# A change to a kernel

A Trainium2 kernel in Tile for eight cores. Each change is traced through the code before it is run; then its result is given, and at the end why.

## The inputs

From the reference program:

~~~python
kernel_name = 'mk_seq_preln_d1_jaxref_r4_71c0b6'
~~~

The reference program's inputs, by name, type and shape, before any split over the cores:

~~~text
L0_attn_X: bfloat16 [8, 512, 256]
L0_attn_Wq: bfloat16 [256, 1024]
L0_attn_Wk: bfloat16 [256, 256]
L0_attn_Wv: bfloat16 [256, 256]
L0_attn_Wo: bfloat16 [1024, 256]
L0_ffn_ln1_g: bfloat16 [256]
L0_ffn_ln1_b: bfloat16 [256]
L0_ffn_w1: bfloat16 [1024, 256]
L0_ffn_b1: bfloat16 [1024]
L0_ffn_ln2_g: bfloat16 [1024]
L0_ffn_ln2_b: bfloat16 [1024]
L0_ffn_w2: bfloat16 [256, 1024]
L0_ffn_b2: bfloat16 [256]
~~~

## The kernel

This version passes the check below.

~~~python
from contextlib import ExitStack
import ml_dtypes
import numpy as np
import concourse.bass as bass
from concourse import mybir
from concourse.libnrt import PhysicalAddress, get_dma_mask_from_physical, logical_to_physical_core_id
BF = mybir.dt.bfloat16
F32 = mybir.dt.float32
ALU = mybir.AluOpType
ACT = mybir.ActivationFunctionType
AX = mybir.AxisListType
ET = mybir.EngineType
NT = 7
QW = 55
KW = 122
EPS = 1e-5
BIG = 1e30
def input_shard_spec():
    return {"L0_attn_X": (("core_a", "core_b", "hbm"), None, None)}
def bcast(ap, dims):
    return bass.AP(tensor=ap.tensor, offset=ap.offset, ap=[ap.ap[0]] + dims)
def kernel(tc, ins, outs):
    nc = tc.nc
    x = ins["L0_attn_X"]
    out = outs[0]
    q = np.arange(64)[:, None]
    k = np.arange(128)[None, :]
    ok0 = k <= q
    ok1 = (k <= q + 64) & ((k < 4) | (k >= q + 1))
    j = k - 4
    ok2 = (j < 0) | ((q <= j) & (j <= q + 63))
    ml = np.stack([np.where(o, 0.0, -BIG) for o in (ok0, ok1, ok2)], 1)
    ml = np.concatenate([ml, ml], 0).astype(ml_dtypes.bfloat16)
    qq = np.arange(512)[:, None]
    kk_ = np.arange(512)[None, :]
    mf = np.where((kk_ <= qq) & ((kk_ < 4) | (kk_ >= qq - 63)), 0.0, -3e38).astype(ml_dtypes.bfloat16)
    ident_d = nc.inline_tensor(np.eye(128).astype(ml_dtypes.bfloat16), name="ident_c")
    ml_d = nc.inline_tensor(ml.reshape(128, 384), name="maskl_c")
    mf_d = nc.inline_tensor(mf, name="maskf_c")
    with (
        tc.sbuf_pool(name="const", bufs=1) as cp,
        tc.sbuf_pool(name="work", bufs=2) as wp,
        tc.psum_pool(name="psum", bufs=1) as pp,
        ExitStack() as es,
    ):
        xt = cp.tile([128, 4, 256], BF, name="xt")
        xv = x[0].rearrange("(i p) d -> p i d", p=128)
        nc.sync.dma_start(out=xt[:, 0:2, :], in_=xv[:, 0:2, :])
        nc.scalar.dma_start(out=xt[:, 2:4, :], in_=xv[:, 2:4, :])
        ident = cp.tile([128, 128], BF, name="ident")
        nc.scalar.dma_start(out=ident[:], in_=ident_d[:, :])
        wk = cp.tile([128, 2, 256], BF, name="wk")
        wv = cp.tile([128, 2, 256], BF, name="wv")
        wq = cp.tile([128, 2, 1024], BF, name="wq")
        nc.scalar.dma_start(out=wk[:], in_=ins["L0_attn_Wk"].rearrange("(k p) n -> p k n", p=128))
        wqv = ins["L0_attn_Wq"].rearrange("(k p) (cc half c d) -> k cc half p c d", p=128, cc=2, half=2, c=4)
        wqd = wq[:].rearrange("p k (cc c half d) -> k cc half p c d", cc=2, half=2, c=4)
        for cc in range(2):
            for half in range(2):
                for kk in range(2):
                    nc.sync.dma_start(out=wqd[kk, cc, half], in_=wqv[kk, cc, half])
        nc.scalar.dma_start(out=wv[:], in_=ins["L0_attn_Wv"].rearrange("(k p) n -> p k n", p=128))
        maskl = cp.tile([128, 3, 128], BF, name="maskl")
        nc.sync.dma_start(out=maskl[:].rearrange("p a b -> p (a b)"), in_=ml_d[:, :])
        pid = nc.gpsimd.partition_id()
        own = cp.tile([128, 512], BF, name="own")
        og = cp.tile([128, 1], BF, name="og")
        nc.gpsimd.dma_start(out=own[:, 0:256], in_=ins["L0_ffn_w1"][bass.ds(pid * 128, 128), :])
        nc.gpsimd.dma_start(
            out=own[:, 256:512].rearrange("p (c h) -> p c h", c=2),
            in_=ins["L0_ffn_w2"].rearrange("(c p) h -> p c h", p=128)[:, :, bass.ds(pid * 128, 128)],
        )
        vecs = cp.tile([32, 128], BF, name="vecs")
        nc.vector.memset(vecs[:], 0.0)
        for name, r0, n in (
            ("ln1_g", 0, 2),
            ("ln1_b", 2, 2),
            ("b1", 4, 8),
            ("ln2_g", 12, 8),
            ("ln2_b", 20, 8),
        ):
            nc.sync.dma_start(
                out=vecs[r0 : r0 + n, :],
                in_=ins["L0_ffn_" + name].rearrange("(n p) -> n p", p=128),
            )
        b2row = cp.tile([1, 256], BF, name="b2row")
        nc.sync.dma_start(out=b2row[:], in_=ins["L0_ffn_b2"].rearrange("(o n) -> o n", o=1))
        wo = cp.tile([128, 8, 256], BF, name="wo")
        wov = ins["L0_attn_Wo"].rearrange("(cc half c d) n -> cc half d c n", cc=2, half=2, c=4, d=64)
        for cc in range(2):
            for half in range(2):
                nc.sync.dma_start(
                    out=wo[half * 64 : half * 64 + 64, cc * 4 : cc * 4 + 4, :], in_=wov[cc, half]
                )
        maskf = cp.tile([128, 4, 512], BF, name="maskf")
        nc.sync.dma_start(out=maskf[:], in_=mf_d.rearrange("(i p) n -> p i n", p=128))
        ones = cp.tile([128, 128], BF, name="ones")
        nc.vector.memset(ones[:], 1.0)
        ones32 = cp.tile([128, 128], F32, name="ones32")
        nc.vector.memset(ones32[:], 1.0)
        mhalf = cp.tile([128, 2], F32, name="mhalf")
        nc.vector.memset(mhalf[:], -0.5)
        xT = cp.tile([128, 2, 520], BF, name="xT")
        qT = cp.tile([128, 8, 520], BF, name="qT")
        kp = cp.tile([128, 2, 520], BF, name="kp")
        v = cp.tile([128, 8, 4, 65], BF, name="v")
        rall = cp.tile([128, 9, 2, 4], F32, name="rall")
        w2g = cp.tile([128, 8, 256], BF, name="w2g")
        for t in (xT[:, :, 512:520], qT[:, :, 512:520], kp[:, :, 512:520]):
            nc.vector.memset(t, 0.0)
        for t in (v[:, :, :, 64:65], rall[:]):
            nc.vector.memset(t, 1.0)
        def warm(n):
            wt = pp.tile([128, 512], F32, name="warm", tag="s", bufs=2)
            for i in range(n):
                nc.tensor.matmul(
                    wt[:], lhsT=ones[:], rhs=bcast(ones[:, 0:1], [[0, 4], [1, 128]]), start=True, stop=True
                )
        wall = cp.tile([128, 8, 768], BF, name="wall")
        mineW = cp.tile([128, 768], BF, name="mineW")
        aall = cp.tile([128, 8, 2], F32, name="aall")
        every = [cp.tile([128, 8, 256], BF, name="every%d" % i) for i in range(4)]
        mine = [cp.tile([128, 256], BF, name="mine%d" % i) for i in range(4)]
        cl = es.enter_context(
            tc.collective(
                replica_groups=[list(range(8))],
                shared_outs=[aall[:], wall[:]] + [e[:] for e in every],
                sems=6,
            )
        )
        st4 = cp.tile([128, 4, 6], F32, name="st4")
        mv4 = cp.tile([128, 4, 2], F32, name="mv4")
        rs4 = cp.tile([128, 4], F32, name="rs4")
        xn = cp.tile([128, 4, 256], BF, name="xn")
        def norm1_stats():
            for i in range(2):
                nc.vector.bn_stats(out=st4[:, i, :], in_=xt[:, i, :])
            for i in range(4):
                nc.vector.bn_aggr(out=mv4[:, i, :], in_=st4[:, i, :])
                if i < 2:
                    nc.vector.bn_stats(out=st4[:, i + 2, :], in_=xt[:, i + 2, :])
                if i % 2 == 1:
                    rs = rs4[:, i - 1 : i + 1]
                    nc.vector.tensor_scalar(
                        out=rs, in0=mv4[:, i - 1 : i + 1, 1], scalar1=EPS, scalar2=None, op0=ALU.add
                    )
                    nc.gpsimd.tensor_tensor(out=rs, in0=rs, in1=mhalf[:], op=ALU.pow)
        def norm1(h):
            pT = pp.tile([128, 2, 256], BF, name="pT", tag="s", bufs=2)
            for e in range(2):
                i = 2 * h + e
                nc.vector.tensor_scalar(
                    out=xn[:, i, :],
                    in0=xt[:, i, :],
                    scalar1=mv4[:, i, 0:1],
                    scalar2=rs4[:, i : i + 1],
                    op0=ALU.subtract,
                    op1=ALU.mult,
                )
                for c in range(2):
                    nc.tensor.transpose(
                        pT[:, c, e * 128 : e * 128 + 128], xn[:, i, c * 128 : c * 128 + 128], ident[:]
                    )
            dst = xT[:, :, h * 256 : h * 256 + 256]
            if h == 0:
                nc.scalar.copy(out=dst, in_=pT[:])
            else:
                nc.vector.tensor_copy(out=dst, in_=pT[:])
        def queries(h, c):
            pq = pp.tile([128, 2, 256], F32, name="pq", tag="o" if h == 0 and c < 4 else "y", bufs=2)
            for e in range(2):
                for kk in range(2):
                    nc.tensor.matmul(
                        pq[:, e, :],
                        lhsT=wq[:, kk, (c + e) * 128 : (c + e) * 128 + 128],
                        rhs=xT[:, kk, h * 256 : h * 256 + 256],
                        start=kk == 0,
                        stop=kk == 1,
                    )
            dst = qT[:, c : c + 2, h * 256 : h * 256 + 256]
            if c % 4 == 0:
                nc.scalar.copy(out=dst, in_=pq[:])
            else:
                nc.vector.tensor_copy(out=dst, in_=pq[:])
        kA = cp.tile([128, 2, NT, KW], BF, name="kA")
        def keys():
            for cc in range(2):
                pk = pp.tile([128, 512], F32, name="pk", tag="s", bufs=2)
                for kk in range(2):
                    nc.tensor.matmul(
                        pk[:],
                        lhsT=wk[:, kk, cc * 128 : cc * 128 + 128],
                        rhs=xT[:, kk, 0:512],
                        start=kk == 0,
                        stop=kk == 1,
                    )
                if cc == 0:
                    nc.scalar.copy(out=kp[:, cc, 0:512], in_=pk[:])
                else:
                    nc.vector.tensor_copy(out=kp[:, cc, 0:512], in_=pk[:])
            for cc in range(2):
                nc.vector.tensor_copy(out=kA[:, cc, :, 0:4], in_=bcast(kp[:, cc, 0:4], [[0, NT], [1, 4]]))
                nc.vector.tensor_copy(
                    out=kA[:, cc, :, 4:KW], in_=bcast(kp[:, cc, 65:66], [[QW, NT], [1, 118]])
                )
        def vals(t2):
            pv = pp.tile([128, 2, 4, 64], F32, name="pv", tag="y" if t2 else "o", bufs=2)
            for e in range(2):
                t = t2 * 2 + e
                off, n = (0, 128) if t == 0 else (6 + t * QW, KW)
                for kk in range(2):
                    nc.tensor.matmul(
                        pv[0:n, e, :, :],
                        lhsT=xT[:, kk, off : off + n],
                        rhs=wv[:, kk, :],
                        start=kk == 0,
                        stop=kk == 1,
                    )
            if t2 == 0:
                nc.scalar.copy(out=v[:, 0, :, 0:64], in_=pv[:, 0, :, :])
                nc.scalar.copy(out=v[0:KW, 1, :, 0:64], in_=pv[0:KW, 1, :, :])
            else:
                nc.scalar.copy(out=v[0:KW, t2 * 2 : t2 * 2 + 2, :, 0:64], in_=pv[0:KW])
            t0 = max(t2 * 2, 1)
            n = t2 * 2 + 2 - t0
            nc.vector.tensor_copy(
                out=v[0:4, t0 : t0 + n, :, 0:64], in_=bcast(v[0:4, 0, :, 0:64], [[0, n], [65, 4], [1, 64]])
            )
        yT = cp.tile([128, 8, 520], BF, name="yT")
        units = [(0, 0, 64, 0, 64), (0, 1, 128, 64, 64)] + [(t, 2, KW, 73 + QW * t, QW) for t in range(1, 8)]
        def scores(ui):
            t, mi, nk, q0, nq = units[ui]
            ps = pp.tile([128, 2, 512], F32, name="ps_s", tag="s", bufs=2)
            for half in range(2):
                hs = slice(half * 64, half * 64 + nq)
                nc.tensor.matmul(
                    ps[0:nk, half, 0 : 8 * nq],
                    lhsT=maskl[hs, mi, 0:nk],
                    rhs=bcast(ident[hs, half * 64 : half * 64 + 1], [[0, 8], [1, nq]]),
                    start=True,
                    stop=False,
                )
            for cc in range(2):
                for half in range(2):
                    hs = slice(half * 64, half * 64 + 64)
                    nc.tensor.matmul(
                        ps[0:nk, half, cc * 4 * nq : (cc + 1) * 4 * nq],
                        lhsT=kp[hs, cc, 0:nk] if t == 0 else kA[hs, cc, t - 1, :],
                        rhs=qT[hs, cc * 4 : cc * 4 + 4, q0 : q0 + nq],
                        start=False,
                        stop=cc == 1,
                    )
            p = wp.tile([128, 2, 512], BF, name="p", bufs=3)
            nc.scalar.activation(
                out=p[0:nk, :, 0 : 8 * nq], in_=ps[0:nk, :, 0 : 8 * nq], func=ACT.Exp, scale=0.125
            )
            return p
        yns = {}
        def values(ui, pm):
            t, mi, nk, q0, nq = units[ui]
            yn = wp.tile([128, 2, 2, 2, 64], BF, name="yn", bufs=4)
            yns[ui] = yn
            for cc in range(2):
                po = pp.tile([128, 2, 2, 65], F32, name="po", tag="o", bufs=2)
                for half in range(2):
                    for hp in range(2):
                        o = cc * 4 * nq + hp * 2 * nq
                        nc.tensor.matmul(
                            po[0 : 2 * nq, hp, half, :],
                            lhsT=pm[0:nk, half, o : o + 2 * nq],
                            rhs=v[0:nk, t, cc * 2 + half, :],
                            start=True,
                            stop=True,
                        )
                r = rall[0 : 2 * nq, ui, cc, :]
                nc.vector.reciprocal(
                    out=r.rearrange("p (a b) -> p a b", a=2), in_=po[0 : 2 * nq, :, :, 64]
                )
                nc.vector.tensor_tensor(
                    out=yn[0 : 2 * nq, cc].rearrange("p a b d -> p (a b) d"),
                    in0=po[0 : 2 * nq].rearrange("p a b d -> p (a b) d")[:, :, 0:64],
                    in1=bcast(r, [[1, 4], [0, 64]]),
                    op=ALU.mult,
                )
        def turn(ui):
            t, mi, nk, q0, nq = units[ui]
            yn = yns[ui]
            py = pp.tile([128, 8 * 64], BF, name="py", tag="y", bufs=2)
            for cc in range(2):
                for hp in range(2):
                    o = (cc * 4 + hp * 2) * nq
                    nc.tensor.transpose(
                        py[:, o : o + 2 * nq],
                        yn[0 : 2 * nq, cc, hp].rearrange("p b d -> p (b d)"),
                        ident[0 : 2 * nq, 0 : 2 * nq],
                    )
            dst = yT[:, :, q0 : q0 + nq]
            pv = py[:, 0 : 8 * nq].rearrange("p (c q) -> p c q", q=nq)
            if ui >= 7:
                nc.vector.tensor_copy(out=dst, in_=pv)
            else:
                nc.scalar.copy(out=dst, in_=pv)
        av = cp.tile([128, 2], F32, name="av")
        vc = cp.tile([128, 32], F32, name="vc")
        vcb = cp.tile([128, 32], BF, name="vcb")
        def ternary_sums():
            asum = cp.tile([128, 2], F32, name="asum")
            junk = cp.tile([128, 512], BF, name="junk")
            for i in range(2):
                fs = slice(i * 256, i * 256 + 256)
                nc.vector.scalar_tensor_tensor(
                    out=junk[:, fs],
                    in0=own[:, fs],
                    scalar=-1.0,
                    in1=own[:, fs],
                    op0=ALU.mult,
                    op1=ALU.max,
                    accum_out=asum[:, i : i + 1],
                )
            cl.remote_dma_broadcast_einops(
                aall[:], asum[:], remote_sem=cl.sems[4], repeat="R p f -> S p R f"
            )
            cl.wait_inc(cl.sems[4], 16, acquire=[aall[:]])
        def ternary_weights():
            pa = pp.tile([128, 8, 2], F32, name="pa", tag="y", bufs=2)
            nc.tensor.matmul(
                pa[:].rearrange("p r w -> p (r w)"),
                lhsT=ones32[:],
                rhs=aall[:].rearrange("p r w -> p (r w)"),
                start=True,
                stop=True,
            )
            thr = cp.tile([128, 4], F32, name="thr")
            nc.vector.tensor_reduce(
                out=av[:], in_=pa[:].rearrange("p r w -> p w r"), axis=AX.X, op=ALU.add
            )
            nc.vector.tensor_scalar(
                out=av[:], in0=av[:], scalar1=1.0 / 262144, scalar2=1e-5, op0=ALU.mult, op1=ALU.max
            )
            nc.vector.tensor_scalar(out=thr[:, 0:2], in0=av[:], scalar1=0.5, scalar2=None, op0=ALU.mult)
            nc.vector.tensor_scalar(out=thr[:, 2:4], in0=av[:], scalar1=-0.5, scalar2=None, op0=ALU.mult)
            lo = cp.tile([128, 512], BF, name="lo")
            hi = cp.tile([128, 512], BF, name="hi")
            hls.extend([lo, hi, thr])
        def ternary_split(i):
            lo, hi, thr = hls
            fs = slice(i * 256, i * 256 + 256)
            nc.gpsimd.tensor_scalar(
                out=lo[:, fs], in0=own[:, fs], scalar1=thr[:, 2 + i : 3 + i], scalar2=None, op0=ALU.is_lt
            )
            nc.gpsimd.tensor_scalar(
                out=hi[:, fs], in0=own[:, fs], scalar1=thr[:, i : i + 1], scalar2=None, op0=ALU.is_gt
            )
            nc.gpsimd.tensor_tensor(out=hi[:, fs], in0=hi[:, fs], in1=lo[:, fs], op=ALU.subtract)
        hls = []
        def ternary_send():
            hi = hls[1]
            pw = pp.tile([128, 512], BF, name="pw", tag="y", bufs=2)
            for c in range(4):
                nc.tensor.transpose(pw[:, c * 128 : c * 128 + 128], hi[:, c * 128 : c * 128 + 128], ident[:])
            nc.scalar.copy(out=mineW[:, 0:512], in_=pw[:])
            ogf = cp.tile([128, 1], F32, name="ogf")
            nc.vector.tensor_copy(out=ogf[:], in_=og[:])
            nc.vector.tensor_scalar(
                out=mineW[:, 512:768], in0=mineW[:, 256:512], scalar1=ogf[:], scalar2=None, op0=ALU.mult
            )
            cl.remote_dma_broadcast_einops(
                wall[:], mineW[:], remote_sem=cl.sems[5], repeat="R p f -> S p R f"
            )
            cl.wait_inc(cl.sems[5], 16, acquire=[wall[:]])
        bfull = cp.tile([128, 256], F32, name="bfull")
        gs = cp.tile([128, 256], F32, name="gs")
        def vectors():
            pvec = pp.tile([128, 32], BF, name="pvec", tag="y", bufs=2)
            nc.tensor.transpose(pvec[:], vecs[:], ident[0:32, 0:32])
            nc.vector.tensor_copy(out=vc[:], in_=pvec[:])
            nc.vector.tensor_copy(out=vcb[:], in_=vc[:])
        def rows():
            pgb = pp.tile([128, 2, 256], F32, name="pgb", tag="s", bufs=2)
            for w in range(2):
                for jj in range(8):
                    nc.tensor.matmul(
                        pgb[:, w, :],
                        lhsT=ones[:] if w == 0 else bcast(vcb[:, 20 + jj : 21 + jj], [[0, 128]]),
                        rhs=wall[:, jj, 512:768] if w == 0 else wall[:, jj, 256:512],
                        start=jj == 0,
                        stop=jj == 7,
                    )
            nc.scalar.activation(out=gs[:], in_=pgb[:, 0, :], func=ACT.Copy, scale=1.0 / 1024)
            nc.scalar.activation(out=bfull[:], in_=pgb[:, 1, :], func=ACT.Copy, scale=av[:, 1:2])
        def center(eng, jjs):
            for jj in jjs:
                eng.tensor_tensor(
                    out=w2g[:, jj, :], in0=wall[:, jj, 512:768], in1=gs[:], op=ALU.subtract
                )
        def rows2():
            pb2 = pp.tile([128, 256], F32, name="pb2", tag="s", bufs=2)
            nc.tensor.matmul(pb2[:], lhsT=ones[0:1, :], rhs=b2row[:], start=True, stop=True)
            nc.vector.tensor_tensor(out=bfull[:], in0=bfull[:], in1=pb2[:], op=ALU.add)
        yT4 = yT[:, :, 0:512].rearrange("p c (i q) -> p c i q", q=128)
        x2 = cp.tile([128, 4, 256], F32, name="x2")
        zz = cp.tile([128, 4, 256], BF, name="zz")
        hT = cp.tile([128, 2, 512], BF, name="hT")
        uT = cp.tile([128, 8, 4, 129], BF, name="uT")
        nc.vector.memset(uT[:, :, :, 128:129], 1.0)
        def project(i):
            po = pp.tile([128, 256], F32, name="pw_o", tag="y" if i in (0, 1) else "s", bufs=2)
            for c in range(8):
                nc.tensor.matmul(
                    po[:], lhsT=yT4[:, c, i, :], rhs=wo[:, c, :], start=c == 0, stop=c == 7
                )
            nc.vector.tensor_tensor(out=x2[:, i, :], in0=po[:], in1=xt[:, i, :], op=ALU.add)
            st = wp.tile([128, 6], F32, name="st", bufs=4)
            mv = wp.tile([128, 2], F32, name="mv", bufs=4)
            rs = wp.tile([128, 1], F32, name="rs", bufs=4)
            nc.vector.bn_stats(out=st[:], in_=x2[:, i, :])
            nc.vector.bn_aggr(out=mv[:], in_=st[:])
            nc.vector.tensor_scalar(
                out=rs[:], in0=mv[:, 1:2], scalar1=1.0 + EPS, scalar2=EPS * EPS, op0=ALU.mult, op1=ALU.add
            )
            nc.gpsimd.tensor_tensor(out=rs[:], in0=rs[:], in1=mhalf[:, 0:1], op=ALU.pow)
            mvs[i] = (mv, rs)
        mvs = {}
        def standard(i):
            mv, rs = mvs[i]
            nc.vector.tensor_scalar(
                out=zz[:, i, :], in0=x2[:, i, :], scalar1=mv[:, 0:1], scalar2=rs[:], op0=ALU.subtract, op1=ALU.mult
            )
        def addb(i):
            nc.gpsimd.tensor_tensor(out=x2[:, i, :], in0=x2[:, i, :], in1=bfull[:], op=ALU.add)
        def turn_hidden(i2):
            pz = pp.tile([128, 2, 256], BF, name="pz", tag="y", bufs=2)
            for e in range(2):
                i = i2 * 2 + e
                for c in range(2):
                    nc.tensor.transpose(
                        pz[:, c, e * 128 : e * 128 + 128], zz[:, i, c * 128 : c * 128 + 128], ident[:]
                    )
            ts = slice(i2 * 256, i2 * 256 + 256)
            for c in range(2):
                nc.vector.tensor_scalar(
                    out=hT[:, c, ts],
                    in0=pz[:, c, :],
                    scalar1=vc[:, c : c + 1],
                    scalar2=vc[:, 2 + c : 3 + c],
                    op0=ALU.mult,
                    op1=ALU.add,
                )
        def hidden(i2, j2s=range(4)):
            ts = slice(i2 * 256, i2 * 256 + 256)
            for j2 in j2s:
                for e in range(2):
                    jj = j2 * 2 + e
                    pu = pp.tile([128, 256], F32, name="pu", tag="oy"[jj % 2], bufs=2)
                    for c in range(2):
                        nc.tensor.matmul(
                            pu[:],
                            lhsT=wall[:, jj, c * 128 : c * 128 + 128],
                            rhs=hT[:, c, ts],
                            start=c == 0,
                            stop=c == 1,
                        )
                    nc.scalar.activation(
                        out=uT[:, jj, i2 * 2 : i2 * 2 + 2, 0:128],
                        in_=pu[:].rearrange("p (e q) -> p e q", e=2),
                        func=ACT.Gelu,
                        scale=av[:, 0:1],
                        bias=vc[:, 4 + jj : 5 + jj],
                    )
        def guard():
            ok = cp.tile([128, 72], F32, name="ok")
            cnt = cp.tile([128, 1], F32, name="cnt")
            rf = rall[:].rearrange("p a b c -> p (a b c)")
            nc.vector.tensor_scalar(out=ok[:], in0=rf, scalar1=1e-30, scalar2=None, op0=ALU.is_gt)
            nc.vector.scalar_tensor_tensor(
                out=ok[:], in0=rf, scalar=1e30, in1=ok[:], op0=ALU.is_lt, op1=ALU.mult, accum_out=cnt[:]
            )
            return cnt
        def verdict(cnt):
            bad = cp.tile([1, 1], mybir.dt.int32, name="bad")
            pc = pp.tile([1, 1], F32, name="pc", tag="s", bufs=2)
            nc.tensor.matmul(pc[:], lhsT=cnt[:], rhs=ones32[:, 0:1], start=True, stop=True)
            nc.vector.tensor_scalar(
                out=bad[:], in0=pc[:], scalar1=128 * 72 - 0.5, scalar2=None, op0=ALU.is_lt
            )
            return bad
        def redo(bad):
            flag = nc.values_load(
                bad[0:1, 0:1], engines=[ET.PE, ET.DVE, ET.Activation, ET.Pool, ET.SP], min_val=0, max_val=1
            )
            with tc.If(flag > 0):
                vp = cp.tile([128, 4, 2, 128], BF, name="vp")
                for t in range(4):
                    pv = pp.tile([128, 256], F32, name="pvf", tag="o", bufs=2)
                    for kk in range(2):
                        nc.tensor.matmul(
                            pv[:],
                            lhsT=xT[:, kk, t * 128 : t * 128 + 128],
                            rhs=wv[:, kk, :],
                            start=kk == 0,
                            stop=kk == 1,
                        )
                    nc.vector.tensor_copy(out=vp[:, t].rearrange("p a b -> p (a b)"), in_=pv[:])
                kf = cp.tile([128, 512], BF, name="kf")
                vf = cp.tile([128, 4, 128], BF, name="vf")
                with tc.For_i(0, 2) as cc:
                    nc.vector.tensor_copy(out=kf[:], in_=kp[:, bass.ds(cc, 1), 0:512])
                    nc.vector.tensor_copy(out=vf[:], in_=vp[:, :, bass.ds(cc, 1), :])
                    with tc.For_i(0, 4) as c4:
                        with tc.For_i(0, 4) as i:
                            exact(kf, vf, cc * 4 + c4, i)
                with tc.For_i(0, 4) as i:
                    project(bass.ds(i, 1))
                    standard(bass.ds(i, 1))
                addb(0)
                turn_hidden(0)
                hidden(0)
        def exact(kf, vf, c, i):
            qf = wp.tile([128, 128], BF, name="qf", bufs=2)
            qv = qT[:, :, 0:512].rearrange("p c (i q) -> p c i q", q=128)
            nc.vector.tensor_copy(out=qf[:], in_=qv[:, bass.ds(c, 1), bass.ds(i, 1), :])
            for half in range(2):
                hs = slice(half * 64, half * 64 + 64)
                ps = pp.tile([128, 512], F32, name="psf", tag="o", bufs=2)
                nc.tensor.matmul(ps[:], lhsT=qf[hs, :], rhs=kf[hs, :], start=True, stop=True)
                sm = wp.tile([128, 512], F32, name="smf", bufs=2)
                mx = wp.tile([128, 4], F32, name="mxf", bufs=2)
                pr = wp.tile([128, 512], BF, name="prf", bufs=2)
                pt = wp.tile([128, 4, 128], BF, name="ptf", bufs=2)
                nc.vector.tensor_tensor(out=sm[:], in0=ps[:], in1=maskf[:, bass.ds(i, 1), :], op=ALU.add)
                nc.vector.tensor_reduce(out=mx[:, 0:1], in_=sm[:], axis=AX.X, op=ALU.max)
                nc.vector.tensor_scalar(
                    out=mx[:, 1:2], in0=mx[:, 0:1], scalar1=-0.125, scalar2=None, op0=ALU.mult
                )
                nc.scalar.activation(
                    out=sm[:], in_=sm[:], func=ACT.Exp, scale=0.125, bias=mx[:, 1:2], accum_out=mx[:, 2:3]
                )
                nc.vector.reciprocal(out=mx[:, 3:4], in_=mx[:, 2:3])
                nc.vector.tensor_scalar(
                    out=pr[:], in0=sm[:], scalar1=mx[:, 3:4], scalar2=None, op0=ALU.mult
                )
                pq = pp.tile([128, 4, 128], BF, name="pqf", tag="y", bufs=2)
                for t in range(4):
                    nc.tensor.transpose(pq[:, t, :], pr[:, t * 128 : t * 128 + 128], ident[:])
                nc.vector.tensor_copy(out=pt[:], in_=pq[:])
                po = pp.tile([128, 128], F32, name="pof", tag="y", bufs=2)
                for t in range(4):
                    nc.tensor.matmul(po[:], lhsT=vf[:, t, :], rhs=pt[:, t, :], start=t == 0, stop=t == 3)
                yv = yT[hs, :, 0:512].rearrange("p c (i q) -> p c i q", q=128)
                nc.vector.tensor_copy(out=yv[:, bass.ds(c, 1), bass.ds(i, 1), :], in_=po[hs, :])
        pfs = {}
        def final_stats(i):
            pg = pp.tile([128, 129], F32, name="pg", tag="s", bufs=2)
            for jj in range(8):
                lhs = uT[:, jj, i, 0:128]
                nc.tensor.matmul(pg[:], lhsT=lhs, rhs=uT[:, jj, i, :], start=jj == 0, stop=jj == 7)
            sc = wp.tile([128, 8], F32, name="sc", bufs=4)
            pfs[i] = sc
            jk = wp.tile([128, 128], F32, name="jk", bufs=2)
            nc.vector.tensor_scalar(
                out=sc[:, 1:2], in0=pg[:, 128:129], scalar1=1.0 / 1024, scalar2=None, op0=ALU.mult
            )
            nc.vector.scalar_tensor_tensor(
                out=jk[:], in0=pg[:, 0:128], scalar=1.0 / 1024, in1=ident[:], op0=ALU.mult, op1=ALU.mult, accum_out=sc[:, 0:1]
            )
            nc.vector.tensor_scalar(
                out=sc[:, 2:3], in0=sc[:, 1:2], scalar1=sc[:, 1:2], scalar2=EPS, op0=ALU.mult, op1=ALU.subtract
            )
            nc.vector.tensor_tensor(out=sc[:, 3:4], in0=sc[:, 0:1], in1=sc[:, 2:3], op=ALU.subtract)
            nc.gpsimd.tensor_tensor(out=sc[:, 4:5], in0=sc[:, 3:4], in1=mhalf[:, 0:1], op=ALU.pow)
        def final(i):
            sc = pfs[i]
            pf = pp.tile([128, 256], F32, name="pf", tag="s", bufs=2)
            for jj in range(8):
                lhs = uT[:, jj, i, 0:128]
                nc.tensor.matmul(pf[:], lhsT=lhs, rhs=w2g[:, jj, :], start=jj == 0, stop=jj == 7)
            nc.vector.tensor_tensor(out=sc[:, 5:6], in0=sc[:, 4:5], in1=av[:, 1:2], op=ALU.mult)
            nc.vector.scalar_tensor_tensor(
                out=mine[i][:], in0=pf[:], scalar=sc[:, 5:6], in1=x2[:, i, :], op0=ALU.mult, op1=ALU.add
            )
        def send(i):
            ov = out[:, i * 128 : i * 128 + 128, :].rearrange("r p d -> p r d")
            for arm in tc.SwitchCoreId([ET.Pool, ET.SP]):
                lg = arm.logical
                rank = lg % 8
                if rank == 0:
                    n = 0
                    for r in range(1, 8):
                        s = logical_to_physical_core_id(lg + r, arm.node_id_4, trn_type="TRN2")
                        n += bin(get_dma_mask_from_physical(s, arm.pa.phys)).count("1")
                    cl.wait_inc(cl.sems[i], n, acquire=[every[i][:]])
                    nc.sync.dma_start(out=ov[:, 1:8, :], in_=every[i][:, 1:8, :])
                    nc.sync.dma_start(out=ov[:, 0, :], in_=mine[i][:])
                else:
                    dst = PhysicalAddress.from_phys(
                        logical_to_physical_core_id(lg - rank, arm.node_id_4, trn_type="TRN2")
                    )
                    cl.remote_dma(
                        every[i][:, rank, :],
                        mine[i][:],
                        remote_sem=cl.sems[i],
                        pid=dst.pnc,
                        routing_id=dst.rid,
                        dma_engine_mask=get_dma_mask_from_physical(arm.pa.phys, dst.phys),
                    )
        with tc.manual_schedule():
            warm(13)
            norm1_stats()
            nc.gpsimd.dma_start(
                out=og[:], in_=ins["L0_ffn_ln2_g"].rearrange("(p o) -> p o", o=1)[bass.ds(pid * 128, 128), :]
            )
            norm1(0)
            norm1(1)
            ternary_sums()
            queries(0, 0)
            queries(0, 2)
            queries(0, 4)
            queries(0, 6)
            keys()
            vals(0)
            ps = {}
            for ui in range(12):
                if ui < 9:
                    ps[ui] = scores(ui)
                if ui >= 3:
                    turn(ui - 3)
                if 1 <= ui < 10:
                    values(ui - 1, ps[ui - 1])
                if ui == 0:
                    queries(1, 0)
                    queries(1, 2)
                    vectors()
                if ui == 1:
                    queries(1, 4)
                    queries(1, 6)
                    ternary_weights()
                    ternary_split(0)
                if ui == 2:
                    vals(1)
                    ternary_split(1)
                if ui == 3:
                    vals(2)
                if ui == 5:
                    ternary_send()
                    vals(3)
                    project(0)
                if ui == 6:
                    standard(0)
                if ui == 8:
                    project(1)
                if ui == 9:
                    standard(1)
                    cnt = guard()
                if ui == 10:
                    rows()
                    turn_hidden(0)
            rows2()
            center(nc.gpsimd, [0, 1, 2])
            project(2)
            hidden(0, [0])
            project(3)
            standard(2)
            bad = verdict(cnt)
            hidden(0, [1, 2])
            standard(3)
            addb(0)
        redo(bad)
        with tc.manual_schedule():
            turn_hidden(1)
            hidden(0, [3])
            center(nc.vector, [3, 4, 5, 6, 7])
            hidden(1, [0])
            addb(1)
            final_stats(0)
            addb(2)
            hidden(1, [1])
            final(0)
            hidden(1, [2])
            final_stats(1)
            send(0)
            addb(3)
            hidden(1, [3])
            final(1)
            send(1)
            for i in (2, 3):
                final_stats(i)
                final(i)
                send(i)
~~~

## The check

Each version is built for the chip and then run in the instruction-level simulator with its race detector on. The run must end, and the outputs must be finite and agree with the reference within bounds. A version can fail by a data race, a semaphore race, a deadlock, NaN or inf, wrong values, a read of memory that it has not written, or a refusal by the build. The simulator fills memory that was never written with NaN and refuses most reads of bytes that still belong to an earlier tile. Tile gives a tile its slot at its first write; tiles of one tag take their slots in the order in which the code first writes them, while other ready work may be reordered; a deadlock over slots is found when the kernel is built.

## Change 1, to the kernel above

~~~diff
--- before.py
+++ after.py
@@ -375,19 +375,20 @@
             nc.tensor.transpose(pvec[:], vecs[:], ident[0:32, 0:32])
             nc.vector.tensor_copy(out=vc[:], in_=pvec[:])
             nc.vector.tensor_copy(out=vcb[:], in_=vc[:])
-        def rows():
-            pgb = pp.tile([128, 2, 256], F32, name="pgb", tag="s", bufs=2)
-            for w in range(2):
-                for jj in range(8):
-                    nc.tensor.matmul(
-                        pgb[:, w, :],
-                        lhsT=ones[:] if w == 0 else bcast(vcb[:, 20 + jj : 21 + jj], [[0, 128]]),
-                        rhs=wall[:, jj, 512:768] if w == 0 else wall[:, jj, 256:512],
-                        start=jj == 0,
-                        stop=jj == 7,
-                    )
-            nc.scalar.activation(out=gs[:], in_=pgb[:, 0, :], func=ACT.Copy, scale=1.0 / 1024)
-            nc.scalar.activation(out=bfull[:], in_=pgb[:, 1, :], func=ACT.Copy, scale=av[:, 1:2])
+        def rows(w):
+            pgb = pp.tile([128, 256], F32, name="pgb", tag="s", bufs=2)
+            for jj in range(8):
+                nc.tensor.matmul(
+                    pgb[:],
+                    lhsT=ones[:] if w == 0 else bcast(vcb[:, 20 + jj : 21 + jj], [[0, 128]]),
+                    rhs=wall[:, jj, 512:768] if w == 0 else wall[:, jj, 256:512],
+                    start=jj == 0,
+                    stop=jj == 7,
+                )
+            if w == 0:
+                nc.scalar.activation(out=gs[:], in_=pgb[:], func=ACT.Copy, scale=1.0 / 1024)
+            else:
+                nc.scalar.activation(out=bfull[:], in_=pgb[:], func=ACT.Copy, scale=av[:, 1:2])
         def center(eng, jjs):
             for jj in jjs:
                 eng.tensor_tensor(
@@ -409,6 +410,10 @@
                 nc.tensor.matmul(
                     po[:], lhsT=yT4[:, c, i, :], rhs=wo[:, c, :], start=c == 0, stop=c == 7
                 )
+            pos[0] = po
+        pos = {}
+        def residual(i):
+            po = pos[0]
             nc.vector.tensor_tensor(out=x2[:, i, :], in0=po[:], in1=xt[:, i, :], op=ALU.add)
             st = wp.tile([128, 6], F32, name="st", bufs=4)
             mv = wp.tile([128, 2], F32, name="mv", bufs=4)
@@ -511,6 +516,7 @@
                             exact(kf, vf, cc * 4 + c4, i)
                 with tc.For_i(0, 4) as i:
                     project(bass.ds(i, 1))
+                    residual(bass.ds(i, 1))
                     standard(bass.ds(i, 1))
                 addb(0)
                 turn_hidden(0)
@@ -550,7 +556,7 @@
                 nc.vector.tensor_copy(out=yv[:, bass.ds(c, 1), bass.ds(i, 1), :], in_=po[hs, :])
         pfs = {}
         def final_stats(i):
-            pg = pp.tile([128, 129], F32, name="pg", tag="s", bufs=2)
+            pg = pp.tile([128, 129], F32, name="pg", tag="y", bufs=2)
             for jj in range(8):
                 lhs = uT[:, jj, i, 0:128]
                 nc.tensor.matmul(pg[:], lhsT=lhs, rhs=uT[:, jj, i, :], start=jj == 0, stop=jj == 7)
@@ -588,9 +594,9 @@
                     for r in range(1, 8):
                         s = logical_to_physical_core_id(lg + r, arm.node_id_4, trn_type="TRN2")
                         n += bin(get_dma_mask_from_physical(s, arm.pa.phys)).count("1")
+                    nc.sync.dma_start(out=ov[:, 0, :], in_=mine[i][:])
                     cl.wait_inc(cl.sems[i], n, acquire=[every[i][:]])
                     nc.sync.dma_start(out=ov[:, 1:8, :], in_=every[i][:, 1:8, :])
-                    nc.sync.dma_start(out=ov[:, 0, :], in_=mine[i][:])
                 else:
                     dst = PhysicalAddress.from_phys(
                         logical_to_physical_core_id(lg - rank, arm.node_id_4, trn_type="TRN2")
@@ -619,46 +625,49 @@
             keys()
             vals(0)
             ps = {}
-            for ui in range(12):
-                if ui < 9:
-                    ps[ui] = scores(ui)
-                if ui >= 3:
-                    turn(ui - 3)
-                if 1 <= ui < 10:
+            for ui in range(9):
+                ps[ui] = scores(ui)
+                if ui >= 1:
                     values(ui - 1, ps[ui - 1])
+                if ui >= 2:
+                    turn(ui - 2)
+                if ui < 4:
+                    queries(1, ui * 2)
                 if ui == 0:
-                    queries(1, 0)
-                    queries(1, 2)
-                    vectors()
-                if ui == 1:
-                    queries(1, 4)
-                    queries(1, 6)
                     ternary_weights()
                     ternary_split(0)
+                    ternary_split(1)
                 if ui == 2:
+                    vectors()
+                if ui == 3:
                     vals(1)
-                    ternary_split(1)
-                if ui == 3:
+                if ui == 4:
+                    ternary_send()
+                if ui == 5:
                     vals(2)
-                if ui == 5:
-                    ternary_send()
-                    vals(3)
                     project(0)
+                    residual(0)
                 if ui == 6:
                     standard(0)
-                if ui == 8:
+                if ui == 7:
+                    vals(3)
                     project(1)
-                if ui == 9:
-                    standard(1)
-                    cnt = guard()
-                if ui == 10:
-                    rows()
-                    turn_hidden(0)
+                    residual(1)
+            standard(1)
+            rows(0)
+            values(8, ps[8])
+            turn(7)
+            project(2)
+            cnt = guard()
+            center(nc.gpsimd, [0, 1])
+            turn(8)
+            residual(2)
+            turn_hidden(0)
+            rows(1)
             rows2()
-            center(nc.gpsimd, [0, 1, 2])
-            project(2)
+            project(3)
             hidden(0, [0])
-            project(3)
+            residual(3)
             standard(2)
             bad = verdict(cnt)
             hidden(0, [1, 2])
~~~

### Trace

1. The hunks, in order.
- `rows()` becomes `rows(w)`: `pgb` shrinks from [128,2,256] to [128,256] F32, tag "s"; w=0 writes `gs`, w=1 writes `bfull`.
- `project` ends with `pos[0] = po`; the new `residual(i)` takes `pos[0]` and writes `x2`, `st`, `mv`, `rs`, `mvs`.
- `redo` gains `residual(bass.ds(i, 1))`.
- `final_stats`: `pg` moves from tag "s" to tag "y".
- `send`, rank 0: the DMA of `mine[i]` goes ahead of `cl.wait_inc`.
- First schedule: the loop runs 9 trips, not 12. `values` precedes `turn`, which now lags by 2. `queries`, `vals`, the `ternary_*` calls, `vectors`, `project`, `rows`, `guard`, `center` and `turn_hidden` are re-placed, and the gpsimd `center` list changes.

2. Is `rows(w)` legal, and does each input exist? `pgb` is 1 KiB, inside one 2 KiB bank, and each call is a single group with `start=jj == 0`. `rows(0)` reads `ones` and `wall`. `wall` is filled through `ternary_send()` at ui=4, whose `cl.wait_inc(cl.sems[5], 16, acquire=[wall[:]])` precedes it. `rows(1)` also needs `vcb`, written by `vectors()` at ui=2, and `av`, written by `ternary_weights()` at ui=0. `rows2` adds to `bfull` after `rows(1)`. All present.

3. Can `pos[0]` hand `residual` the wrong tile? The call order is project(0), residual(0); project(1), residual(1); project(2), residual(2); project(3), residual(3). No second `project` falls inside a pair, and `redo` pairs them within one body.
- Tile 2 sits in tag "s" from `project(2)` to `residual(2)`. Between them stand `guard`, `center` and `turn(8)`; only `turn(8)` takes PSUM, from tag "y".
- Tile 3 sits in "s" while `hidden(0, [0])` takes "o" and "y". `pc` in `verdict` (tag "s") comes after `residual(3)`.

No waiter holds the slot that its own release needs.

4. Does moving `pg` to "y" overfill PSUM or form a cycle? "s" has two slots of 4 KiB (`ps_s`), which is 4 banks; "o" and "y" have two slots of 2 KiB each, 2 banks each; the total is 8. `pg` is 129*4 = 516 bytes. In the second schedule "y" gets pu(jj=7) of hidden(0), pu(jj=1) of hidden(1), then `pg` for i=0, then pu(jj=3). Each is released by one ScalarE or VectorE reader placed before the next need. The readers of `pg` wait only on its own matmuls, on older VectorE work and on the early load of `ident`. Closed.

5. In `send`, does the early DMA race? It writes `ov[:, 0, :]`, while the other DMA writes `ov[:, 1:8, :]`: disjoint rows. It reads `mine[i]`, written by `final(i)`, called before `send(i)`; the tile dependency covers that. The count n and `cl.sems[i]` do not change.

6. Does each `scores(ui)` find its queries? Queries are written by half: h=0 covers columns 0..255, h=1 covers 256..511. The column ranges are ui=0: 0..63, ui=1: 64..127, ui=2: 128..182, ui=3: 183..237, ui=4: 238..292. The first need of h=1 is ui=4. `queries(1, ui * 2)` runs for ui=0..3 with c = 0, 2, 4, 6, each covering two chunks, so all eight are in place before `scores(4)`. ui=8 reads 458..512; column 512 lies in the memset 512:520.

7. Does each `values(ui)` find `v`? units give t=0,0,1,2,3,4,5,6,7.
- t=0,1 come from `vals(0)` before the loop.
- `vals(1)` (t=2,3) is at the end of ui=3; `values(3)`, t=2, is at ui=4.
- `vals(2)` (t=4,5) is at ui=5; `values(5)`, t=4, is at ui=6.
- `vals(3)` (t=6,7) is at ui=7; `values(7)`, t=6, is at ui=8.
- `values(8)`, t=7, follows the loop.

Each read has its writer. `guard()` comes after `values(8)`, so all nine units of `rall` have their results.

8. Does each `project(i)` find `yT`?
- project(0), columns 0..127, needs turns 0 and 1; at ui=5 turn(3) is done.
- project(1), 128..255, needs turns 2, 3, 4; at ui=7 turn(5) is done.
- project(2), 256..383, needs turns 4, 5, 6; it follows turn(7).
- project(3), 384..511, needs turns 6, 7, 8; it follows turn(8).

`yn` has 4 buffers and `turn` lags `values` by one unit; `p` has 3 with a lag of one. `standard(1)` precedes `turn_hidden(0)`, and `standard(0)` ran at ui=6.

9. Ternary moves: both `ternary_split` calls follow `ternary_weights` (`thr`, `lo`, `hi`), and `ternary_send` at ui=4 reads `hi` after them. Broadcasts and their waits are unchanged. These close.

10. Does `center` still cover `w2g`? The old first schedule had `center(nc.gpsimd, [0, 1, 2])`; the new one has `center(nc.gpsimd, [0, 1])`. The removed call is not replaced elsewhere in the diff. The second schedule, which no hunk touches, has `center(nc.vector, [3, 4, 5, 6, 7])`. The union is {0,1,3,4,5,6,7}: jj=2 is absent.

11. Does anything else write `w2g[:, 2, :]`? The tile is made by `w2g = cp.tile([128, 8, 256], BF, name="w2g")`. The memset lists cover `xT`, `qT`, `kp`, `v`, `rall`, not `w2g`, and its only writer is `out=w2g[:, jj, :]` in `center`. `redo` does not call `center`. So 256*2 = 512 bytes per partition, bytes 1024..1535 of the tile's row, stay unwritten.

12. Is the slice read? `final(i)` runs `rhs=w2g[:, jj, :]` for jj in range(8). The third matmul of `final(0)`, jj=2, streams the unwritten 512 bytes on every core, outside any condition. The const pool has bufs=1 and the tile has its own tag, so no earlier tile supplies data. The fill there is NaN.

13. Weighing. Steps 2 to 9 close, so nothing is met earlier. Step 12 is certain on every schedule: `final(0)` reads memory that was never written. The unwritten read ranks first and NaN second. The forecast is a failure by a read of unwritten memory, at `w2g[:, 2, :]`.

Verdict before the run: it reads memory that it has not written, or goes out of bounds (chance of passing: 2 in 100).

### Result

The version read memory that it had not written, or went out of bounds.

~~~text
concourse.bass_interp.WorkerFailure: Worker process crashed during simulation: 2 (exit code 1), 3 (exit code 1), 4 (exit code 1), 5 (exit code 1), 6 (exit code 1), 7 (exit code 1), 8 (exit code 1)
Worker 2 raised RuntimeError: Attempt to read data for sbuf tensor w2g_156 (id: 26) accessed memory that's uninitialized
(The other workers' errors are in this exception's `raised`, and on stderr.)
~~~

## Trying a fix

Step 10, with steps 11 and 12, found this fault. The message's `w2g_156` is the tile `w2g`, whose slice jj=2 no `center` call writes. Worker 2 is the one quoted, and the message lists 2 to 8. A repair must supply that slice before `final(0)`.

~~~diff
--- before.py
+++ after.py
@@ -678,5 +678,5 @@
             turn_hidden(1)
             hidden(0, [3])
-            center(nc.vector, [3, 4, 5, 6, 7])
+            center(nc.vector, [2, 3, 4, 5, 6, 7])
             hidden(1, [0])
             addb(1)
~~~

The two lists now cover jj 0 to 7 once each, and the Vector call precedes `final(0)`. Its inputs `wall` and `gs` are ready since `rows(0)`, and the shortened gpsimd list stays. The instruction takes no PSUM slot and changes no count. What could still show is a second fault behind the first, in the reordered loop, the split `project` or the tag of `pg`; the recount finds none. Chance of passing: 91 in 100.

The patched version passed the check.

The run confirms that the missing index was what stopped the failing version, and it shows no second fault in the reordered code; the patched version was not run on a chip. The patch cures the fault: slice 2 gets its real centred weights. Every part of the change stays, the shorter gpsimd list included, and Vector takes one more `tensor_tensor`. Adding 2 to the list in `center(nc.gpsimd, [0, 1])` would be another place to mend.

## Why change 1 failed

The rule comes from the check and the message: a matmul's read of bytes never written, here of `w2g`, is refused. Before the change, `center(nc.gpsimd, [0, 1, 2])` and `center(nc.vector, [3, 4, 5, 6, 7])` together gave each slice that `final(i)` reads a writer.

A chip would be harmed too (not run): by the code, the jj=2 term would multiply whatever bytes SBUF held there, and all four `final(i)` calls use that slice.

The trace in hindsight. The forecast was right, and steps 10 to 12 decided it.

Step 4 is false in "Each is released by one ScalarE or VectorE reader": `pg` has two VectorE readers, the `tensor_scalar` on column 128 and the `scalar_tensor_tensor` on columns 0 to 127. Its account of what "y" gets in the second schedule also leaves out `pz` of `turn_hidden(1)`, which comes first and likewise has two VectorE readers. The slot conclusion depends on neither slip.

The patched version keeps the split `rows`, the `pos` hand-over, `pg` in tag "y" and the earlier output DMA. Its pass supports the closures of steps 2 to 9 in the simulator only.

To carry over. When a change moves work between two engines by editing index lists, take the union of all the lists and compare it with the range that the consumer loops over; here one list lost an index that the other never gained.
